# A change to a kernel

A Trainium2 kernel in raw Bass. Each change is traced through the code before it is run; then its result is given, and at the end why.

## The inputs

From the reference program:

~~~python
kernel_name = 'mk_gnn_resnorm_d1_gnn_r8_15c3ff'
~~~

The reference program's inputs, by name, type and shape:

~~~text
x: float32 [1250, 768]
src: int32 [41250]
dst: int32 [41250]
edge_weight1: float32 [41250, 1]
L0_gnn_W_ah: float32 [768, 768]
L0_gnn_b_ah: float32 [768]
L0_gnn_W0: float32 [768, 768]
L0_gnn_a_src0: float32 [4, 192]
L0_gnn_a_dst0: float32 [4, 192]
L0_gnn_b0: float32 [768]
L0_gnn_W1: float32 [768, 768]
L0_gnn_a_src1: float32 [4, 192]
L0_gnn_a_dst1: float32 [4, 192]
L0_gnn_b1: float32 [768]
L0_gnn_W2: float32 [768, 768]
L0_gnn_a_src2: float32 [4, 192]
L0_gnn_a_dst2: float32 [4, 192]
L0_gnn_b2: float32 [768]
L0_gnn_W_out: float32 [2304, 768]
L0_gnn_b_out: float32 [768]
~~~

## The kernel

This version passes the check below. Parts that the changes do not touch are left out, as marked.

~~~python
from contextlib import ExitStack
import concourse.bass as bass
from concourse import mybir
N, D = 1250, 768
LAYERS, HEADS = 3, 4
C = D // HEADS
EDGES = 41250
SLOPE = 0.2
EPS = 1e-05
PT = 125
NT = N // PT
KP = 128
KT = D // KP
LH = LAYERS * HEADS
CK = 3
CHUNKS = EDGES // (PT * CK)
FIELD = 7
DSLOTS = 4
SPARE = 8
AHEAD = CHUNKS + SPARE
BANK = 512
COLS = [(c, min(BANK, N - c)) for c in range(0, N, BANK)]
GROUPS = [(g, min(4, NT - g)) for g in range(0, NT, 4)]
HALF = D // 2
HW = C + 1
PAIRS = LH // 2
HI_FIRST = 3
HEAD_START = 3
FEAT = 6
EARLY = 2
U_AT = 3
PK = 2 * C // KP
OK = LAYERS * KT
PSLOTS = 4
XSLOTS = 2
VSLOTS = 5
NOBODY = -3.0e38
HUGE = 1.0e30
def gnn_program(nc, x, src, dst, W_ah, b_ah, W_all, a_all, b_all, W_out, b_out, out):
    f32, f32r, f16, bf16, i32 = mybir.dt.float32, mybir.dt.float32r, mybir.dt.float16, mybir.dt.bfloat16, mybir.dt.int32
    ALU, ACT, AX = mybir.AluOpType, mybir.ActivationFunctionType, mybir.AxisListType
    ds = bass.ds
    h_dram = nc.dram_tensor("h_dram", (LH, N, C), f32).ap()
    as_dram = nc.dram_tensor("as_dram", (LH, N), f32).ap()
    u_dram = nc.dram_tensor("u_dram", (2 * LH, N), f32).ap()
    xs_dram = nc.dram_tensor("xs_dram", (NT, KP, OK, PT), f32).ap()
    with ExitStack() as ctx:
        def sb(name, shape, dt=f32):
            return ctx.enter_context(nc.sbuf_tensor(name, shape, dt))
        def sem(name):
            return ctx.enter_context(nc.semaphore(name))
        at = {}
        def region(name, words):
            at[name] = -(-nc.sbuf_base // 32) * 32
            return sb(name, [128, words])
        R_CNT = region("R_CNT", NT * N + 4)
        R_CNTT = region("R_CNTT", NT * N + 4)
        R_SMALL = region("R_SMALL", 4072)
        R_HOUT = region("R_HOUT", 2 * D)
        R_X1 = region("R_X1", 7592)
        R_W = region("R_W", OK * D)
        assert at["R_SMALL"] == at["R_CNTT"] + 4 * (NT * N + 4)
        def rounded(name, region, start, shape):
            return nc.alloc_sbuf_tensor_at(name, [128, *shape], f32r, offset=at[region] + 4 * start)
        def view(region, start, rows, shape, dt=f32):
            size = 1
            for s in shape:
                size *= s
            words = size * (2 if dt in (f16, bf16) else 4) // 4
            v = region[0:rows, start:start + words]
            if dt != f32:
                v = v.bitcast(dt)
            names = "abcd"[:len(shape)]
            if len(shape) > 1:
                v = v.rearrange(f"p ({' '.join(names)}) -> p {' '.join(names)}",
                                **dict(zip(names[1:], shape[1:])))
            return v, start + words
        cnt, _ = view(R_CNT, 0, PT, (NT, N))
        cntT, _ = view(R_CNTT, 0, PT, (NT, N))
# ... lines 80 to 86 left out
        x1T, _ = view(R_X1, 0, KP, (KT, N))
        xin, _ = view(R_CNTT, 0, PT, (NT, D))
        Wv, o = view(R_SMALL, 0, KP, (VSLOTS, D))
        Wa, _ = view(R_SMALL, o, KP, (2, C), bf16)
        W_ah_sb, o = view(R_W, 0, KP, (KT, D))
        xT, _ = view(R_W, o, KP, (KT, N))
        W_sb, _ = view(R_W, 0, KP, (LAYERS, KT, D))
        Wo_sb, _ = view(R_W, 0, KP, (OK, D))
        src1h, o = view(R_SMALL, 0, PT, (CK, N), f16)
        dst1h, o = view(R_SMALL, o, PT, (2, CK, 128), f16)
        diag, o = view(R_SMALL, o, PT, (2 * N - PT + 1,), f16)
        nodes, _ = view(R_SMALL, o, PT, (N,), f16)
        dist, _ = view(R_X1, o_dist, PT, (DSLOTS, CK, PT))
        asB, o = view(R_SMALL, 0, PT, (2, N))
        masked, _ = view(R_SMALL, o, PT, (2, N), bf16)
        z, _ = view(R_SMALL, 2 * N, PT, (2, NT, LH))
        uB, o = view(R_CNT, 0, PT, (2, 2, N))
        expo, o = view(R_CNT, o, PT, (XSLOTS, N))
        prob, _ = view(R_CNT, o, PT, (PSLOTS, N))
        hB, _ = view(R_SMALL, 0, PT, (2, NT, HW))
        att, o = view(R_X1, 0, PT, (NT, 2 * C))
        xsT, _ = view(R_X1, o, KP, (PK, N))
        Wo_hi = rounded("Wo_hi", "R_CNTT", 0, (OK, D))
        Wo_lo = rounded("Wo_lo", "R_W", 0, (OK, D))
        xs_first, _ = view(R_CNT, 0, KP, (OK, PT))
        xs_raw = [view(R_CNT, 9508, KP, (OK, PT))[0], view(R_CNT, 2 * N, KP, (OK, PT))[0]]
        xs_hi = [rounded("xs_hi0", "R_X1", 0, (OK, PT)), rounded("xs_hi1", "R_CNT", 5000, (OK, PT))]
        xs_lo = [rounded("xs_lo0", "R_X1", 2256, (OK, PT)), rounded("xs_lo1", "R_CNT", 5000 + 2256, (OK, PT))]
        early = OK - PK
        xres, _ = view(R_HOUT, 0, PT, (2, D))
        yt, o = view(R_SMALL, OK * D - NT * N - 4, PT, (2, D))
        boB, _ = view(R_SMALL, o, PT, (D,))
        yo, _ = view(R_X1, 2 * 2256, PT, (2, D))
        h_outs, _ = view(R_HOUT, 0, 128, (2, D))
        h_out = h_outs[0:PT]
        aB = h_outs
        ident = sb("ident", [128, 128])
        ident16 = diag[:, N - PT:N]
        zero16 = diag[:, 0:PT]
        before = sb("before", [NT, NT])
        u_place = sb("u_place", [128, NT * 2 * LH])
        u = u_place[0:PT].rearrange("p (t h) -> p t h", t=NT)
        V = u_place[:, 0:KT * 2 * LH].rearrange("p (k h) -> p k h", k=KT)
        asad = sb("asad", [PT, NT, 2 * LH])
        s08 = sb("s08", [PT, NT, LH])
        s02 = sb("s02", [PT, NT, LH])
        amax = sb("amax", [PT, NT, LH])
        asadT = h_outs[0:2 * LH].rearrange("p a f -> p (a f)")[:, 0:N]
# ... lines 135 to 143 left out
        mv = sb("mv", [PT, 2, 2])
        rstd = sb("rstd", [PT, 2, 2])
        epsc = sb("epsc", [PT, 1])
        uT, _ = view(R_SMALL, 0, 2 * LH, (N,))
        ps = ctx.enter_context(nc.psum_tensor("ps", [128, 8 * BANK], f32))
        bank = lambda b: ps[:, b * BANK:(b + 1) * BANK]
        def out_at(q, t):
            return t * 256 + (3 * BANK if q == 1 and t >= 4 else 0)
        OWN_FIRST = list(range(4, NT)) + list(range(4))
        names = """edges_in x_in wah_in small_in consts_made edges_f edgesT_ps edgesT_sb reach_sb reachT_ps
            ab_sb rows_ps table_sb xT_ps xT_even xT_odd dst_ready dist_done onehot_ready onehot_free acc_ready acc_free
            v_made x1_ps x1_sb asad_ps asadT_ps asadT_sb as_stored
            cntT_ps cntT_sb masked_done max_made mask_ready scores_ready b_pair_sb uT_ps uT_sb u_stored
            w_in h_ps h_sb x_ready exp_done p_ready p_used hB_ones
            rsum_sb rinv_sb out_evac attT_ps attT_sb xs_stored xs_free u_used wo_in
            first_in late_hi late_lo bo_in wo_hi wo_used wo_lo xs_hi xs_lo res_used y_ps y_sum stat_done std_done yo_ready chain pchain amax_done""".split()
        S = {n: sem(n) for n in names}
        asB_in = [sem("asB_in0"), sem("asB_in1")]
        h_stored = [sem("h_stored0"), sem("h_stored1")]
        uB_in = [sem("uB_in0"), sem("uB_in1")]
# ... lines 164 to 170 left out
        def chunks_of(eng, b):
            v = eng.value_load(table[0:1, ds(b, 1)], min_val=SPARE << 2 * FIELD,
                               max_val=(AHEAD + CHUNKS * NT + 1 << 2 * FIELD) - 1)
            n = 1 << FIELD
            return eng.snap(v % n), eng.snap(v // n % n), eng.snap(v // (n * n))
        @block.sync
        def _(sp):
            sp.dma_start(e_int[:, 0], dst.rearrange("(c k e) -> c k e", k=CK, e=PT)).then_inc(S["edges_in"], 16)
            sp.dma_start(e_int[:, 1], src.rearrange("(c k e) -> c k e", k=CK, e=PT)).then_inc(S["edges_in"], 16)
            sp.dma_start(xin, x.rearrange("(t p) f -> p t f", p=PT)).then_inc(S["x_in"], 16)
            sp.dma_start(W_ah_sb, W_ah.rearrange("(k p) f -> p k f", p=KP)).then_inc(S["wah_in"], 16)
            sp.dma_start(b_ah_sb[:], b_ah).then_inc(S["small_in"], 16)
            sp.dma_start(b_all_sb[:], b_all).then_inc(S["small_in"], 16)
            sp.wait_ge(S["acc_ready"], NT)
            for l in range(LAYERS):
                if l > 0:
                    sp.wait_ge(S["v_made"], 2 * HEADS * KT * l)
                sp.dma_start(aB.rearrange("p w f -> p (w f)"),
                             a_all[l:l + 1].rearrange("l w f -> l (w f)").broadcast_to((KP, 2 * D))).then_inc(a_in[l], 16)
                for k in range(KT):
                    i = KT * l + k
                    if i >= VSLOTS:
                        sp.wait_ge(S["v_made"], 2 * HEADS * (i - VSLOTS + 1))
                    sp.dma_start(Wv[:, i % VSLOTS], W_all[l, k * KP:(k + 1) * KP]).then_inc(wv_in[i % VSLOTS], 16)
            sp.wait_ge(S["x1_ps"], KT)
            for l in range(LAYERS):
                sp.dma_start(W_sb[:, l], W_all[l].rearrange("(k p) f -> p k f", p=KP)).then_inc(S["w_in"], 16)
                if l == 0:
                    sp.wait_ge(S["asadT_sb"], 1)
                    sp.dma_start(as_dram, asadT[0:LH]).then_inc(S["as_stored"], 16)
                    sp.wait_ge(S["as_stored"], 16)
                    for hh in range(2):
                        sp.dma_start(asB[:, hh], as_dram[hh:hh + 1].broadcast_to((PT, N))).then_inc(asB_in[hh], 16)
                if l + 1 < LAYERS:
                    sp.wait_ge(S["w_in"], 16 * (l + 1))
            for hh in range(2, LH):
                sp.wait_ge(S["max_made"], NT * (hh - 1))
                sp.dma_start(asB[:, hh % 2], as_dram[hh:hh + 1].broadcast_to((PT, N))).then_inc(asB_in[hh % 2], 16)
            sp.wait_ge(S["uT_sb"], len(GROUPS))
            sp.dma_start(u_dram, uT).then_inc(S["u_stored"], 16)
            sp.wait_ge(S["u_stored"], 16)
            uu = u_dram.rearrange("(w h) n -> h w n", w=2)
            def load_u(p, q):
                sp.dma_start(uB[:, q], uu[ds(2 * p + q, 1)].broadcast_to((PT, 2, N))).then_inc(uB_in[q], 16)
            def load_h(p, q):
                sp.dma_start(hB[:, q, :, 0:C], h_dram[ds(2 * p + q, 1)].rearrange("o (t n) c -> n (o t) c", n=PT)
                             ).then_inc(hB_in[q], 16)
            for q in range(2):
                load_u(0, q)
            sp.wait_ge(h_stored[0], 16 * (NT // 2 + 1))
            sp.wait_ge(h_stored[1], 16 * (NT // 2 + 1))
            sp.wait_ge(S["hB_ones"], 1)
            for q in range(2):
                load_h(0, q)
            sp.wait_ge(h_stored[0], 16 * (LAYERS * NT // 2 + 1))
            sp.wait_ge(h_stored[1], 16 * (LAYERS * NT // 2 + 1))
            with sp.Fori(1, PAIRS) as p:
                for q in range(2):
                    sp.wait_ge(S["u_used"], 2 * p + q - 1)
                    load_u(p, q)
                    sp.wait_ge(S["p_used"], PSLOTS + NT * (2 * p + q - 1))
                    load_h(p, q)
            sp.wait_ge(S["xs_stored"], 16 * PK * (PAIRS - 1))
            sp.wait_ge(S["u_used"], LH - 1)
            sp.dma_start(xs_first[:, 0:early], xs_dram[0, :, 0:early]).then_inc(S["first_in"], 16)
            sp.wait_ge(S["u_used"], LH)
            sp.dma_start(xs_raw[1][:, 0:early], xs_dram[1, :, 0:early]).then_inc(xs_in[1], 16)
            def load_xs(t):
                if t >= 3:
                    sp.wait_ge(S["xs_hi"], t - 2)
                    sp.wait_ge(S["xs_lo"], t - 2)
                sp.dma_start(xs_raw[t % 2], xs_dram[t]).then_inc(xs_in[t % 2], 16)
            def load_res(t):
                if t >= 2:
                    sp.wait_ge(S["res_used"], t - 1)
                sp.dma_start(xres[:, t % 2], x[t * PT:(t + 1) * PT]).then_inc(res_in[t % 2], 16)
            def store(t):
                sp.wait_ge(S["yo_ready"], t + 1)
                sp.dma_start(out[t * PT:(t + 1) * PT], yo[:, t % 2]).then_inc(out_stored[t % 2], 16)
# ... lines 250 to 265 left out
        def _(pool):
            n = [0]
            def link(ins):
                n[0] += 1
                ins.then_inc(S["pchain"], 1)
                pool.wait_ge(S["pchain"], n[0])
# ... lines 272 to 287 left out
            nc.gpsimd.iota(chunkno[:, 1:2], pattern=[[0, 1]], base=1, channel_multiplier=1,
                           allow_small_or_imprecise_dtypes=True).then_inc(S["consts_made"], 1)
            pool.wait_ge(S["u_stored"], 16)
            nc.gpsimd.memset(hB[:, :, :, C:HW], 1.0).then_inc(S["hB_ones"], 1)
            pool.wait_ge(S["p_used"], PSLOTS + NT)
            pool.dma_start(Wo_sb, W_out.rearrange("(k p) f -> p k f", p=KP)).then_inc(S["wo_in"], 16)
            pool.sem_inc(S["xs_free"], 1)
            with pool.Fori(0, PAIRS) as p:
                for k in range(PK):
                    pool.wait_ge(S["attT_sb"], 9 * p + 3 * k + 4)
                    pool.dma_start(xs_dram.rearrange("t p k n -> p k t n")[:, ds(PK * p + k, 1)],
                                   xsT[:, k].rearrange("p (o t n) -> p o t n", o=1, n=PT)).then_inc(S["xs_stored"], 16)
                pool.wait_ge(S["xs_stored"], 16 * PK * (p + 1))
                pool.sem_inc(S["xs_free"], 1)
        @block.scalar
        def _(act):
# ... lines 304 to 306 left out
            def distances(b, c, g):
                act.wait_ge(S["dst_ready"], g + 1)
                act.wait_ge(S["edgesT_sb"], 2)
                for k in range(CK):
                    nc.scalar.activation(dist[:, ds(g % DSLOTS, 1), k], nodes[:, ds(b * PT, PT)].rearrange("p (o n) -> p o n", o=1),
                                         ACT.Abs, bias=edgeT[:, 0, k, ds(c, 1)], scale=-1.0).then_inc(S["dist_done"], 1)
# ... lines 313 to 325 left out
            def counts_out(b2, half):
                act.wait_ge(S["acc_ready"], 2 * b2 + half + 1)
                nc.scalar.copy(cnt[:, ds(2 * b2 + half, 1)],
                               ps[0:PT, half * 3 * BANK:half * 3 * BANK + N].rearrange("p (o n) -> p o n", o=1)
                               ).then_inc(S["acc_free"], 1)
# ... lines 331 to 339 left out
            for i in range(0, KT * len(GROUPS), 2):
                k, (g, w) = i // len(GROUPS), GROUPS[i % len(GROUPS)]
                act.wait_ge(S["xT_ps"], i + 1)
                nc.scalar.copy(xT[:, k, g * PT:(g + w) * PT], bank(4 + i % 4)[:, 0:w * PT]).then_inc(S["xT_even"], 1)
            act.wait_ge(S["small_in"], 32)
            for step in range(KT * KT):
# ... lines 346 to 350 left out
                if step % KT == KT - 1:
                    m = step // KT
                    act.wait_ge(S["x1_ps"], m + 1)
                    o = (m % 2) * 3 * BANK
                    nc.scalar.activation(x1T[:, m], ps[:, o:o + N], ACT.Relu, bias=b_ah_sb[:, m:m + 1]
                                         ).then_inc(S["x1_sb"], 1)
            act.wait_ge(S["v_made"], 2 * HEADS * KT * LAYERS)
            act.wait_ge(S["asadT_ps"], 1)
            nc.scalar.copy(asadT, ps[0:2 * LH, 0:N]).then_inc(S["asadT_sb"], 1)
            act.wait_ge(S["as_stored"], 16)
            act.wait_ge(S["asad_ps"], 1)
            act.sem_inc(h_stored[0], 16)
            act.sem_inc(h_stored[1], 16)
            def h_tile(l, t):
                act.wait_ge(S["h_ps"], NT * l + t + 1)
                act.wait_ge(h_stored[t % 2], 16 * (NT // 2 * l + t // 2 + 1))
                nc.scalar.copy(h_out[:, t % 2].rearrange("p (c f) -> p c f", c=2),
                               ps[0:PT, (t % 2) * 2 * BANK:(t % 2 + 1) * 2 * BANK]
                               .rearrange("p (c f) -> p c f", c=2)[:, :, 0:HALF]).then_inc(S["h_sb"], 1)
                act.wait_ge(S["h_sb"], NT * l + t + 3)
                act.dma_start(h_dram.rearrange("(l h) n c -> n l h c", l=LAYERS)[t * PT:(t + 1) * PT, ds(l, 1)],
                              h_out[:, t % 2].rearrange("p (o h c) -> p o h c", o=1, h=HEADS)
                              ).then_inc(h_stored[t % 2], 16)
            def exp_tile(p, r):
                p, r = p + r // (2 * NT), r % (2 * NT)
                n = 2 * NT * p + r
                act.wait_ge(S["x_ready"], n + 1)
                act.wait_ge(S["p_used"], n + 1)
                act.wait_ge(S["scores_ready"], 1)
                nc.scalar.activation(prob[:, r % PSLOTS], expo[:, r % XSLOTS], ACT.Exp,
                                     bias=s02[:, r % NT, ds(2 * p + r // NT, 1)]).then_inc(S["exp_done"], 1)
            act.sem_inc(S["exp_done"], XSLOTS)
            act.sem_inc(S["out_evac"], NT + 1)
            act.sem_inc(S["attT_sb"], 1)
            with act.Fori(0, LAYERS - 1) as l:
                for t in range(NT):
                    h_tile(l, t)
            for t in range(NT):
                h_tile(LAYERS - 1, t)
                if t >= NT - PSLOTS // 2:
                    exp_tile(0, 2 * (t - (NT - PSLOTS // 2)))
                    exp_tile(0, 2 * (t - (NT - PSLOTS // 2)) + 1)
                if t == U_AT:
                    for i, (g, w) in enumerate(GROUPS):
                        act.wait_ge(S["uT_ps"], i + 1)
                        nc.scalar.copy(uT[:, g * PT:(g + w) * PT], bank(5 + i)[0:2 * LH, 0:w * PT]
                                       ).then_inc(S["uT_sb"], 1)
            def head_out(p, q):
                act.wait_ge(S["rinv_sb"], 2 * p + q + 1)
                if q == 0:
                    act.wait_ge(S["attT_ps"], 9 * p + 1)
                for t in range(NT):
                    o = out_at(q, t)
                    nc.scalar.activation(att[:, t, q * C:(q + 1) * C], ps[0:PT, o:o + C], ACT.Copy,
                                         scale=rinv[:, q, t:t + 1]).then_inc(S["out_evac"], 1)
            def features(p, k):
                if k == 0:
                    act.wait_ge(S["xs_free"], p + 1)
                    nc.scalar.copy(b_pair[:], b_all_sb[:, ds(PK * p, PK)]).then_inc(S["b_pair_sb"], 1)
                    act.wait_ge(S["b_pair_sb"], p + 1)
                for i, (g, w) in enumerate(GROUPS):
                    act.wait_ge(S["attT_ps"], 9 * p + 3 * k + i + 2)
                    nc.scalar.activation(xsT[:, k, g * PT:(g + w) * PT], bank(5 + i)[:, 0:w * PT], ACT.Relu,
                                         bias=b_pair[:, k:k + 1]).then_inc(S["attT_sb"], 1)
            def pair(p, last):
                for r in range(NT, 2 * NT if last else 3 * NT):
                    exp_tile(p, r)
                    if r == NT + EARLY:
                        head_out(p, 0)
                    if r == 2 * NT + EARLY:
                        head_out(p, 1)
                    if not last and r >= 3 * NT - PK:
                        features(p, r - (3 * NT - PK))
                if last:
                    act.wait_ge(S["p_ready"], LH * NT)
                    act.wait_ge(S["wo_in"], 16)
                    for k in range(HI_FIRST):
                        round_wo(k)
                    head_out(p, 1)
                    for k in range(PK):
                        features(p, k)
            def round_wo(k):
                nc.scalar.copy(Wo_hi[:, k], Wo_sb[:, k]).then_inc(S["wo_hi"], 1)
            for r in range(PSLOTS, NT):
                exp_tile(0, r)
            with act.Fori(0, PAIRS - 1) as p:
                pair(p, False)
            pair(PAIRS - 1, True)
            act.wait_ge(xs_in[1], 16)
            act.wait_ge(S["p_used"], PSLOTS + LH * NT)
            nc.scalar.copy(xs_hi[1][:, 0:early], xs_raw[1][:, 0:early]).then_inc(S["xs_hi"], 1)
            act.wait_ge(S["attT_sb"], 9 * PAIRS + 1)
            nc.scalar.copy(xs_hi[1][:, early:OK], xsT[:, :, PT:2 * PT]).then_inc(S["late_hi"], 1)
            for k in range(HI_FIRST, OK):
                round_wo(k)
            for t in range(NT):
                if 2 <= t + 1 < NT:
# ... lines 448 to 450 left out
                    act.wait_ge(xs_in[(t + 1) % 2], 16 * ((t + 2) // 2 if t % 2 == 0 else (t + 1) // 2))
                    nc.scalar.copy(xs_hi[(t + 1) % 2][:], xs_raw[(t + 1) % 2]).then_inc(S["xs_hi"], 1)
                act.wait_ge(S["stat_done"], t + 1)
                nc.scalar.activation(rstd[:, t % 2, 0:1], mv[:, t % 2, 1:2], ACT.Sqrt, bias=epsc[:, 0:1]).then_inc(S["std_done"], 1)
        @block.vector
        def _(dve):
            n = [0]
            def link(ins):
                n[0] += 1
                ins.then_inc(S["chain"], 1)
                dve.wait_ge(S["chain"], n[0])
# ... lines 462 to 504 left out
            for i in range(1, KT * len(GROUPS), 2):
                k, (g, w) = i // len(GROUPS), GROUPS[i % len(GROUPS)]
                dve.wait_ge(S["xT_ps"], i + 1)
                nc.vector.tensor_copy(xT[:, k, g * PT:(g + w) * PT], bank(4 + i % 4)[:, 0:w * PT]).then_inc(S["xT_odd"], 1)
            for l in range(LAYERS):
                dve.wait_ge(a_in[l], 16)
                for k in range(KT):
                    i = KT * l + k
                    dve.wait_ge(wv_in[i % VSLOTS], 16 * (i // VSLOTS + 1))
                    for w in range(2):
                        for h in range(HEADS):
                            m = 2 * HEADS * i + HEADS * w + h
                            col = w * LH + l * HEADS + h
                            if m >= 2:
                                dve.wait_ge(S["v_made"], m - 1)
                            nc.vector.tensor_tensor_reduce(out=Wa[:, m % 2], in0=Wv[:, i % VSLOTS, h * C:(h + 1) * C],
                                                           in1=aB[:, w, h * C:(h + 1) * C], scale=1.0, scalar=0.0,
                                                           op0=ALU.mult, op1=ALU.add, accum_out=V[:, k, col:col + 1]
                                                           ).then_inc(S["v_made"], 1)
            dve.wait_ge(S["cntT_ps"], NT * len(GROUPS))
            for b in range(NT):
                nc.vector.tensor_scalar(cnt[:, b], cnt[:, b], 0.0, NOBODY, ALU.is_equal, ALU.mult
                                        ).then_inc(S["mask_ready"], 1)
            dve.wait_ge(S["asad_ps"], 1)
            link(nc.vector.tensor_copy(asad[:], bank(7)[0:PT, 0:NT * 2 * LH].rearrange("p (t h) -> p t h", t=NT)))
            nc.vector.tensor_scalar(s08[:], asad[:, :, 0:LH], 1.0 - SLOPE, None, ALU.mult)
            link(nc.vector.tensor_scalar(s02[:], asad[:, :, 0:LH], SLOPE, None, ALU.mult))
            dve.sem_inc(S["scores_ready"], 1)
            dve.wait_ge(S["mask_ready"], NT)
            for hh in range(LH):
                dve.wait_ge(asB_in[hh % 2], 16 * (hh // 2 + 1))
                for b in range(NT):
                    i = NT * hh + b
                    if i >= 2:
                        dve.wait_ge(S["max_made"], i - 1)
                    nc.vector.tensor_tensor_reduce(out=masked[:, i % 2], in0=cnt[:, b], in1=asB[:, hh % 2], scale=1.0,
                                                   scalar=NOBODY, op0=ALU.add, op1=ALU.max,
                                                   accum_out=amax[:, b, hh:hh + 1]).then_inc(S["max_made"], 1)
            dve.wait_ge(S["max_made"], LH * NT)
            ad = asad[:, :, LH:2 * LH]
            link(nc.vector.tensor_tensor(z[:, 0], amax[:], ad, ALU.add))
# ... lines 546 to 550 left out
            dve.sem_inc(S["amax_done"], 1)
            def exponent_tile(p, r):
# ... lines 553 to 555 left out
                if r % NT == 0:
                    dve.wait_ge(uB_in[q], 16 * p + 16)
                dve.wait_ge(S["exp_done"], n + 1)
                nc.vector.scalar_tensor_tensor(out=expo[:, r % XSLOTS], in0=uB[:, q, 0],
                                               scalar=s08[:, r % NT, ds(2 * p + q, 1)], in1=uB[:, q, 1],
                                               op0=ALU.add, op1=ALU.max).then_inc(S["x_ready"], 1)
                if r % NT == NT - 1:
                    dve.wait_ge(S["x_ready"], n + 1)
                    dve.sem_inc(S["u_used"], 1)
            def weight_tile(p, r):
                p, r = p + r // (2 * NT), r % (2 * NT)
                dve.wait_ge(S["exp_done"], 2 * NT * p + r + XSLOTS + 1)
                nc.vector.scalar_tensor_tensor(out=prob[:, r % PSLOTS], in0=prob[:, r % PSLOTS], scalar=HUGE,
                                               in1=cntT[:, r % NT], op0=ALU.min, op1=ALU.mult
                                               ).then_inc(S["p_ready"], 1)
            def invert(p, q):
                dve.wait_ge(S["p_used"], 2 * NT * p + NT * (q + 1) + PSLOTS)
                dve.wait_ge(S["out_evac"], NT * (2 * p + q + 1) + 1)
                for t0, t1 in ((0, 4), (4, NT)):
                    o = out_at(q, t0)
                    ins = nc.vector.tensor_scalar(rsum[:, q, t0:t1], ps[0:PT, o:o + (t1 - t0) * 256]
                                                  .rearrange("p (t w) -> p t w", w=256)[:, :, C], 1e-16, None, ALU.add)
                ins.then_inc(S["rsum_sb"], 1)
                dve.wait_ge(S["rsum_sb"], 2 * p + q + 1)
                nc.vector.reciprocal(rinv[:, q], rsum[:, q]).then_inc(S["rinv_sb"], 1)
            def pair(p, last):
                for r in range(EARLY + 1, (2 * NT if last else 2 * NT + EARLY + 1)):
                    if not (last and r + XSLOTS >= 2 * NT):
                        exponent_tile(p, r + XSLOTS)
                    weight_tile(p, r)
                    if r == NT + EARLY:
                        invert(p, 0)
                invert(p, 1)
# ... lines 589 to 596 left out
            def rest_wo(k):
                dve.wait_ge(S["wo_hi"], k + 1)
                dve.wait_ge(S["wo_used"], k + 1)
                nc.vector.tensor_tensor(Wo_lo[:, k], Wo_sb[:, k], Wo_hi[:, k].bitcast(f32), ALU.subtract
                                        ).then_inc(S["wo_lo"], 1)
            def rest_xs(t):
                dve.wait_ge(S["xs_hi"], t)
                nc.vector.tensor_tensor(xs_lo[t % 2][:], xs_raw[t % 2], xs_hi[t % 2][:].bitcast(f32), ALU.subtract
                                        ).then_inc(S["xs_lo"], 1)
# ... lines 606 to 642 left out
        def _(pe):
# ... lines 644 to 701 left out
            for m in range(KT):
                if m >= 2:
                    pe.wait_ge(S["x1_sb"], m - 1)
                for k in range(KT):
# ... lines 706 to 709 left out
                    if k == KT - 1:
                        ins.then_inc(S["x1_ps"], 1)
                    step = KT * m + k
                    if step < NT * len(GROUPS):
# ... lines 714 to 719 left out
                        ins.then_inc(S["cntT_ps"], 1)
            pe.wait_ge(S["x1_sb"], KT)
            pe.wait_ge(S["v_made"], 2 * HEADS * KT * LAYERS)
            for k in range(KT):
                for o, w in COLS:
                    ins = mm(ps[0:2 * LH, o:o + w], V[:, k], x1T[:, k, o:o + w], start=(k == 0), stop=(k == KT - 1))
            ins.then_inc(S["asadT_ps"], 1)
            pe.wait_ge(S["cntT_sb"], NT * len(GROUPS))
            pe.wait_ge(S["asadT_sb"], 1)
            for t in range(NT):
                ins = nc.tensor.transpose(bank(7)[0:PT, t * 2 * LH:(t + 1) * 2 * LH], asadT[:, t * PT:(t + 1) * PT],
                                          ident[0:2 * LH, 0:2 * LH])
            ins.then_inc(S["asad_ps"], 1)
            pe.sem_inc(S["h_sb"], 2)
            pe.sem_inc(S["p_used"], PSLOTS)
            def h_layer(l, last):
                pe.wait_ge(S["w_in"], 16 * (l + 1))
                for t in range(NT):
                    pe.wait_ge(S["h_sb"], NT * l + t + 1)
                    for k in range(KT):
                        for c in range(2):
                            o = (t % 2 * 2 + c) * BANK
                            ins = mm(ps[0:PT, o:o + HALF].rearrange("p (o f) -> p o f", o=1), x1T[:, k, t * PT:(t + 1) * PT],
                                     W_sb[:, ds(l, 1), k, c * HALF:(c + 1) * HALF],
                                     start=(k == 0), stop=(k == KT - 1))
                    ins.then_inc(S["h_ps"], 1)
                    if last and t == U_AT:
                        pe.wait_ge(S["amax_done"], 1)
                        for i, (g, w) in enumerate(GROUPS):
                            for tt in range(w):
                                ins = nc.tensor.transpose(bank(5 + i)[0:2 * LH, tt * PT:(tt + 1) * PT], u[:, g + tt],
                                                          ident[0:PT, 0:PT])
                            ins.then_inc(S["uT_ps"], 1)
            with pe.Fori(0, LAYERS - 1) as l:
                h_layer(l, False)
            h_layer(LAYERS - 1, True)
            pe.wait_ge(S["uT_sb"], len(GROUPS))
            pe.wait_ge(S["h_sb"], 2 + LAYERS * NT)
            pe.sem_inc(S["attT_ps"], 1)
            def tile(p, r):
                p, r = p + r // (2 * NT), r % (2 * NT)
                q, j = r // NT, r % NT
                if j == 0:
                    pe.wait_ge(hB_in[q], 16 * p + 16)
                pe.wait_ge(S["p_ready"], 2 * NT * p + r + 1)
                for t in OWN_FIRST:
                    if j == 0 and t == 4:
                        pe.wait_ge(S["out_evac"], NT * (2 * p + q) + 1)
                        if q == 1:
                            pe.wait_ge(S["attT_sb"], 9 * p + 1)
                    if j == 0 and t in (0, 2):
                        pe.wait_ge(S["out_evac"], NT * (2 * p + q) + t + 3)
                    o = out_at(q, t)
                    ins = mm(ps[0:PT, o:o + HW], prob[:, r % PSLOTS, t * PT:(t + 1) * PT], hB[:, q, j],
                             start=(j == 0 and t % 2 == 0), stop=(j == NT - 1), skip_group_check=True)
                ins.then_inc(S["p_used"], 1)
            def features(p, k):
                if k == 0:
                    pe.wait_ge(S["out_evac"], NT * (2 * p + 3) + 1)
                for i, (g, w) in enumerate(GROUPS):
                    if k > 0:
                        pe.wait_ge(S["attT_sb"], 9 * p + 3 * (k - 1) + i + 2)
                    else:
                        pe.wait_ge(S["attT_sb"], 9 * p + 1)
                    for t in range(w):
                        ins = nc.tensor.transpose(bank(5 + i)[:, t * PT:(t + 1) * PT],
                                                  att[:, g + t, k * KP:(k + 1) * KP], ident[0:PT, 0:PT])
                    ins.then_inc(S["attT_ps"], 1)
            def pair(p, last):
                for r in range(FEAT, 2 * NT if last else 2 * NT + FEAT):
                    tile(p, r)
                    if r >= 2 * NT + FEAT - PK:
                        features(p, r - (2 * NT + FEAT - PK))
# ... lines 793 to 832 left out
_OUT = (N, D)
def kernel(**inputs):
# ... lines 835 to 852 left out
    args = [nc.dram_tensor(k, v.shape, mybir.dt.from_np(v.dtype), kind="ExternalInput").ap()
            for k, v in arrays.items()]
    args.append(nc.dram_tensor("out_0", _OUT, mybir.dt.float32, kind="ExternalOutput").ap())
# ... lines 856 to 859 left out
~~~

## The check

Each version is built for the chip and then run in the instruction-level simulator with its race detector on. The run must end, and the outputs must be finite and agree with the reference within bounds. A version can fail by a data race, a semaphore race, a deadlock, NaN or inf, wrong values, a read of memory that it has not written, or a refusal by the build. The simulator fills memory that was never written with NaN and refuses most reads of bytes that still belong to an earlier tile.

## Change 1, to the kernel above

~~~diff
--- before.py
+++ after.py
@@ -24,6 +24,7 @@
 HALF = D // 2
 HW = C + 1
 PAIRS = LH // 2
+PARTS = 2 * LAYERS
 HI_FIRST = 3
 HEAD_START = 3
 FEAT = 6
@@ -40,7 +41,7 @@
     f32, f32r, f16, bf16, i32 = mybir.dt.float32, mybir.dt.float32r, mybir.dt.float16, mybir.dt.bfloat16, mybir.dt.int32
     ALU, ACT, AX = mybir.AluOpType, mybir.ActivationFunctionType, mybir.AxisListType
     ds = bass.ds
-    h_dram = nc.dram_tensor("h_dram", (LH, N, C), f32).ap()
+    h_dram = nc.dram_tensor("h_dram", (N, LH, C), f32).ap()
     as_dram = nc.dram_tensor("as_dram", (LH, N), f32).ap()
     u_dram = nc.dram_tensor("u_dram", (2 * LH, N), f32).ap()
     xs_dram = nc.dram_tensor("xs_dram", (NT, KP, OK, PT), f32).ap()
@@ -60,6 +61,8 @@
         R_X1 = region("R_X1", 7592)
         R_W = region("R_W", OK * D)
         assert at["R_SMALL"] == at["R_CNTT"] + 4 * (NT * N + 4)
+        def up8(words):
+            return -(-words // 8) * 8
         def rounded(name, region, start, shape):
             return nc.alloc_sbuf_tensor_at(name, [128, *shape], f32r, offset=at[region] + 4 * start)
         def view(region, start, rows, shape, dt=f32):
@@ -90,33 +93,43 @@
         Wa, _ = view(R_SMALL, o, KP, (2, C), bf16)
         W_ah_sb, o = view(R_W, 0, KP, (KT, D))
         xT, _ = view(R_W, o, KP, (KT, N))
-        W_sb, _ = view(R_W, 0, KP, (LAYERS, KT, D))
         Wo_sb, _ = view(R_W, 0, KP, (OK, D))
         src1h, o = view(R_SMALL, 0, PT, (CK, N), f16)
         dst1h, o = view(R_SMALL, o, PT, (2, CK, 128), f16)
         diag, o = view(R_SMALL, o, PT, (2 * N - PT + 1,), f16)
         nodes, _ = view(R_SMALL, o, PT, (N,), f16)
         dist, _ = view(R_X1, o_dist, PT, (DSLOTS, CK, PT))
-        asB, o = view(R_SMALL, 0, PT, (2, N))
-        masked, _ = view(R_SMALL, o, PT, (2, N), bf16)
-        z, _ = view(R_SMALL, 2 * N, PT, (2, NT, LH))
-        uB, o = view(R_CNT, 0, PT, (2, 2, N))
-        expo, o = view(R_CNT, o, PT, (XSLOTS, N))
-        prob, _ = view(R_CNT, o, PT, (PSLOTS, N))
+        mask, o = view(R_W, 0, PT, (NT, N), bf16)
+        asB, o_slot = view(R_W, o, PT, (2, N))
+        masked, _ = view(R_SMALL, KT * HALF, PT, (2, N), bf16)
+        z, _ = view(R_SMALL, KT * HALF + N, PT, (2, NT, LH))
+        uT, _ = view(R_SMALL, KT * HALF, 2 * LH, (N,))
+        x1_hi = rounded("x1_hi", "R_CNT", 0, (KT, N))
+        x1_lo = rounded("x1_lo", "R_X1", 0, (KT, N))
+        w_raw, _ = view(R_SMALL, 0, KP, (KT, HALF))
+        wb = up8(o_slot)
+        Wl_hi = [rounded("Wl_hi0", "R_CNT", up8(KT * N), (KT, HALF)), rounded("Wl_hi1", "R_W", wb, (KT, HALF))]
+        Wl_lo = [rounded("Wl_lo0", "R_CNT", up8(KT * N) + KT * HALF, (KT, HALF)),
+                 rounded("Wl_lo1", "R_W", wb + KT * HALF, (KT, HALF))]
+        uB1, o = view(R_CNT, 0, PT, (2, N))
+        prob, o = view(R_CNT, o, PT, (PSLOTS, N))
+        uB0, o = view(R_CNT, o, PT, (2, N))
+        uB = [uB0, uB1]
+        expo, _ = view(R_CNT, o, PT, (XSLOTS, N))
         hB, _ = view(R_SMALL, 0, PT, (2, NT, HW))
         att, o = view(R_X1, 0, PT, (NT, 2 * C))
         xsT, _ = view(R_X1, o, KP, (PK, N))
         Wo_hi = rounded("Wo_hi", "R_CNTT", 0, (OK, D))
         Wo_lo = rounded("Wo_lo", "R_W", 0, (OK, D))
-        xs_first, _ = view(R_CNT, 0, KP, (OK, PT))
-        xs_raw = [view(R_CNT, 9508, KP, (OK, PT))[0], view(R_CNT, 2 * N, KP, (OK, PT))[0]]
-        xs_hi = [rounded("xs_hi0", "R_X1", 0, (OK, PT)), rounded("xs_hi1", "R_CNT", 5000, (OK, PT))]
-        xs_lo = [rounded("xs_lo0", "R_X1", 2256, (OK, PT)), rounded("xs_lo1", "R_CNT", 5000 + 2256, (OK, PT))]
+        xs_first, _ = view(R_CNT, KT * N, KP, (OK, PT))
+        xs_raw = [view(R_CNT, KT * N + OK * PT, KP, (OK, PT))[0], view(R_CNT, 0, KP, (OK, PT))[0]]
+        xs_hi = [rounded("xs_hi0", "R_X1", 0, (OK, PT)), rounded("xs_hi1", "R_CNT", up8(2 * N), (OK, PT))]
+        xs_lo = [rounded("xs_lo0", "R_X1", up8(OK * PT), (OK, PT)), rounded("xs_lo1", "R_CNT", up8(2 * N) + up8(OK * PT), (OK, PT))]
         early = OK - PK
         xres, _ = view(R_HOUT, 0, PT, (2, D))
         yt, o = view(R_SMALL, OK * D - NT * N - 4, PT, (2, D))
         boB, _ = view(R_SMALL, o, PT, (D,))
-        yo, _ = view(R_X1, 2 * 2256, PT, (2, D))
+        yo, _ = view(R_X1, 2 * up8(OK * PT), PT, (2, D))
         h_outs, _ = view(R_HOUT, 0, 128, (2, D))
         h_out = h_outs[0:PT]
         aB = h_outs
@@ -144,7 +157,6 @@
         mv = sb("mv", [PT, 2, 2])
         rstd = sb("rstd", [PT, 2, 2])
         epsc = sb("epsc", [PT, 1])
-        uT, _ = view(R_SMALL, 0, 2 * LH, (N,))
         ps = ctx.enter_context(nc.psum_tensor("ps", [128, 8 * BANK], f32))
         bank = lambda b: ps[:, b * BANK:(b + 1) * BANK]
         def out_at(q, t):
@@ -152,9 +164,9 @@
         OWN_FIRST = list(range(4, NT)) + list(range(4))
         names = """edges_in x_in wah_in small_in consts_made edges_f edgesT_ps edgesT_sb reach_sb reachT_ps
             ab_sb rows_ps table_sb xT_ps xT_even xT_odd dst_ready dist_done onehot_ready onehot_free acc_ready acc_free
-            v_made x1_ps x1_sb asad_ps asadT_ps asadT_sb as_stored
+            v_made x1_ps x1_sb asad_ps asadT_sb as_stored
             cntT_ps cntT_sb masked_done max_made mask_ready scores_ready b_pair_sb uT_ps uT_sb u_stored
-            w_in h_ps h_sb x_ready exp_done p_ready p_used hB_ones
+            x1_hi x1_lo x1_used w_in w_hi w_lo h_ps h_sb x_ready exp_done p_ready p_used hB_ones
             rsum_sb rinv_sb out_evac attT_ps attT_sb xs_stored xs_free u_used wo_in
             first_in late_hi late_lo bo_in wo_hi wo_used wo_lo xs_hi xs_lo res_used y_ps y_sum stat_done std_done yo_ready chain pchain amax_done""".split()
         S = {n: sem(n) for n in names}
@@ -192,36 +204,47 @@
                     if i >= VSLOTS:
                         sp.wait_ge(S["v_made"], 2 * HEADS * (i - VSLOTS + 1))
                     sp.dma_start(Wv[:, i % VSLOTS], W_all[l, k * KP:(k + 1) * KP]).then_inc(wv_in[i % VSLOTS], 16)
+            def load_w(n):
+                if n > 0:
+                    sp.wait_ge(S["w_lo"], n)
+                sp.dma_start(w_raw, W_all[n // 2].rearrange("(k p) f -> p k f", p=KP)
+                             [:, :, n % 2 * HALF:(n % 2 + 1) * HALF]).then_inc(S["w_in"], 16)
+            def load_as(hh):
+                if hh >= 2:
+                    sp.wait_ge(S["max_made"], NT * (hh - 1))
+                sp.dma_start(asB[:, hh % 2], as_dram[hh:hh + 1].broadcast_to((PT, N))).then_inc(asB_in[hh % 2], 16)
+            sp.wait_ge(S["v_made"], 2 * HEADS * KT * LAYERS)
+            load_w(0)
             sp.wait_ge(S["x1_ps"], KT)
-            for l in range(LAYERS):
-                sp.dma_start(W_sb[:, l], W_all[l].rearrange("(k p) f -> p k f", p=KP)).then_inc(S["w_in"], 16)
-                if l == 0:
-                    sp.wait_ge(S["asadT_sb"], 1)
-                    sp.dma_start(as_dram, asadT[0:LH]).then_inc(S["as_stored"], 16)
-                    sp.wait_ge(S["as_stored"], 16)
-                    for hh in range(2):
-                        sp.dma_start(asB[:, hh], as_dram[hh:hh + 1].broadcast_to((PT, N))).then_inc(asB_in[hh], 16)
-                if l + 1 < LAYERS:
-                    sp.wait_ge(S["w_in"], 16 * (l + 1))
+            sp.wait_ge(S["asadT_sb"], 1)
+            sp.dma_start(as_dram, asadT[0:LH]).then_inc(S["as_stored"], 16)
+            load_w(1)
+            sp.wait_ge(S["as_stored"], 16)
+            load_as(0)
+            load_as(1)
+            load_w(2)
             for hh in range(2, LH):
-                sp.wait_ge(S["max_made"], NT * (hh - 1))
-                sp.dma_start(asB[:, hh % 2], as_dram[hh:hh + 1].broadcast_to((PT, N))).then_inc(asB_in[hh % 2], 16)
+                load_as(hh)
+                if hh % 2 and 2 + hh // 2 < PARTS:
+                    load_w(2 + hh // 2)
             sp.wait_ge(S["uT_sb"], len(GROUPS))
             sp.dma_start(u_dram, uT).then_inc(S["u_stored"], 16)
             sp.wait_ge(S["u_stored"], 16)
             uu = u_dram.rearrange("(w h) n -> h w n", w=2)
             def load_u(p, q):
-                sp.dma_start(uB[:, q], uu[ds(2 * p + q, 1)].broadcast_to((PT, 2, N))).then_inc(uB_in[q], 16)
+                sp.dma_start(uB[q], uu[ds(2 * p + q, 1)].broadcast_to((PT, 2, N))).then_inc(uB_in[q], 16)
             def load_h(p, q):
-                sp.dma_start(hB[:, q, :, 0:C], h_dram[ds(2 * p + q, 1)].rearrange("o (t n) c -> n (o t) c", n=PT)
+                sp.dma_start(hB[:, q, :, 0:C].rearrange("n t (o c) -> n t o c", o=1), h_dram.rearrange("(t n) h c -> n t h c", n=PT)[:, :, ds(2 * p + q, 1)]
                              ).then_inc(hB_in[q], 16)
-            for q in range(2):
-                load_u(0, q)
+            sp.wait_ge(S["h_ps"], NT * (PARTS - 1))
+            load_u(0, 0)
             sp.wait_ge(h_stored[0], 16 * (NT // 2 + 1))
             sp.wait_ge(h_stored[1], 16 * (NT // 2 + 1))
             sp.wait_ge(S["hB_ones"], 1)
             for q in range(2):
                 load_h(0, q)
+            sp.wait_ge(S["h_ps"], NT * PARTS)
+            load_u(0, 1)
             sp.wait_ge(h_stored[0], 16 * (LAYERS * NT // 2 + 1))
             sp.wait_ge(h_stored[1], 16 * (LAYERS * NT // 2 + 1))
             with sp.Fori(1, PAIRS) as p:
@@ -288,6 +311,7 @@
             nc.gpsimd.iota(chunkno[:, 1:2], pattern=[[0, 1]], base=1, channel_multiplier=1,
                            allow_small_or_imprecise_dtypes=True).then_inc(S["consts_made"], 1)
             pool.wait_ge(S["u_stored"], 16)
+            pool.wait_ge(S["w_lo"], PARTS)
             nc.gpsimd.memset(hB[:, :, :, C:HW], 1.0).then_inc(S["hB_ones"], 1)
             pool.wait_ge(S["p_used"], PSLOTS + NT)
             pool.dma_start(Wo_sb, W_out.rearrange("(k p) f -> p k f", p=KP)).then_inc(S["wo_in"], 16)
@@ -354,23 +378,38 @@
                     o = (m % 2) * 3 * BANK
                     nc.scalar.activation(x1T[:, m], ps[:, o:o + N], ACT.Relu, bias=b_ah_sb[:, m:m + 1]
                                          ).then_inc(S["x1_sb"], 1)
+            def round_w(n, slot):
+                act.wait_ge(S["w_in"], 16 * n + 16)
+                nc.scalar.copy(Wl_hi[slot][:], w_raw).then_inc(S["w_hi"], 1)
+            act.wait_ge(S["mask_ready"], NT - KT)
+            round_w(0, 0)
+            act.wait_ge(S["x1_sb"], KT)
+            for m in range(KT):
+                act.wait_ge(S["mask_ready"], NT - KT + m + 1)
+                nc.scalar.copy(x1_hi[:, m], x1T[:, m]).then_inc(S["x1_hi"], 1)
             act.wait_ge(S["v_made"], 2 * HEADS * KT * LAYERS)
-            act.wait_ge(S["asadT_ps"], 1)
+            act.wait_ge(S["x1_used"], KT)
             nc.scalar.copy(asadT, ps[0:2 * LH, 0:N]).then_inc(S["asadT_sb"], 1)
             act.wait_ge(S["as_stored"], 16)
             act.wait_ge(S["asad_ps"], 1)
             act.sem_inc(h_stored[0], 16)
             act.sem_inc(h_stored[1], 16)
-            def h_tile(l, t):
-                act.wait_ge(S["h_ps"], NT * l + t + 1)
-                act.wait_ge(h_stored[t % 2], 16 * (NT // 2 * l + t // 2 + 1))
-                nc.scalar.copy(h_out[:, t % 2].rearrange("p (c f) -> p c f", c=2),
-                               ps[0:PT, (t % 2) * 2 * BANK:(t % 2 + 1) * 2 * BANK]
-                               .rearrange("p (c f) -> p c f", c=2)[:, :, 0:HALF]).then_inc(S["h_sb"], 1)
-                act.wait_ge(S["h_sb"], NT * l + t + 3)
-                act.dma_start(h_dram.rearrange("(l h) n c -> n l h c", l=LAYERS)[t * PT:(t + 1) * PT, ds(l, 1)],
-                              h_out[:, t % 2].rearrange("p (o h c) -> p o h c", o=1, h=HEADS)
-                              ).then_inc(h_stored[t % 2], 16)
+            def h_part(l, c, last):
+                for t in range(NT):
+                    i, slot = 5 * c + t // 2, (5 * c + t // 2) % 2
+                    act.wait_ge(S["h_ps"], NT * (2 * l + c) + t + 1)
+                    if t % 2 == 0:
+                        act.wait_ge(h_stored[slot], 16 * (NT // 2 * l + i // 2 + 1))
+                    nc.scalar.copy(h_out[:, slot, t % 2 * HALF:(t % 2 + 1) * HALF],
+                                   bank((2 * c + t) % 4)[0:PT, 0:HALF]).then_inc(S["h_sb"], 1)
+                    if t % 2:
+                        act.wait_ge(S["h_sb"], NT * (2 * l + c) + t + 5)
+                        act.dma_start(h_dram.rearrange("(t p) (m h) c -> p t m (h c)", p=PT, h=2)
+                                      [:, t - 1:t + 1, ds(2 * l + c, 1)],
+                                      h_out[:, slot].rearrange("p (t o f) -> p t o f", t=2, o=1)
+                                      ).then_inc(h_stored[slot], 16)
+                    if t == 0 and not (last and c == 1):
+                        round_w(2 * l + c + 1, 1 - c)
             def exp_tile(p, r):
                 p, r = p + r // (2 * NT), r % (2 * NT)
                 n = 2 * NT * p + r
@@ -383,18 +422,13 @@
             act.sem_inc(S["out_evac"], NT + 1)
             act.sem_inc(S["attT_sb"], 1)
             with act.Fori(0, LAYERS - 1) as l:
-                for t in range(NT):
-                    h_tile(l, t)
-            for t in range(NT):
-                h_tile(LAYERS - 1, t)
-                if t >= NT - PSLOTS // 2:
-                    exp_tile(0, 2 * (t - (NT - PSLOTS // 2)))
-                    exp_tile(0, 2 * (t - (NT - PSLOTS // 2)) + 1)
-                if t == U_AT:
-                    for i, (g, w) in enumerate(GROUPS):
-                        act.wait_ge(S["uT_ps"], i + 1)
-                        nc.scalar.copy(uT[:, g * PT:(g + w) * PT], bank(5 + i)[0:2 * LH, 0:w * PT]
-                                       ).then_inc(S["uT_sb"], 1)
+                for c in range(2):
+                    h_part(l, c, False)
+            for c in range(2):
+                h_part(LAYERS - 1, c, True)
+            for i, (g, w) in enumerate(GROUPS):
+                act.wait_ge(S["uT_ps"], i + 1)
+                nc.scalar.copy(uT[:, g * PT:(g + w) * PT], bank(5 + i)[0:2 * LH, 0:w * PT]).then_inc(S["uT_sb"], 1)
             def head_out(p, q):
                 act.wait_ge(S["rinv_sb"], 2 * p + q + 1)
                 if q == 0:
@@ -431,7 +465,7 @@
                         features(p, k)
             def round_wo(k):
                 nc.scalar.copy(Wo_hi[:, k], Wo_sb[:, k]).then_inc(S["wo_hi"], 1)
-            for r in range(PSLOTS, NT):
+            for r in range(NT):
                 exp_tile(0, r)
             with act.Fori(0, PAIRS - 1) as p:
                 pair(p, False)
@@ -522,22 +556,37 @@
                                                            op0=ALU.mult, op1=ALU.add, accum_out=V[:, k, col:col + 1]
                                                            ).then_inc(S["v_made"], 1)
             dve.wait_ge(S["cntT_ps"], NT * len(GROUPS))
-            for b in range(NT):
-                nc.vector.tensor_scalar(cnt[:, b], cnt[:, b], 0.0, NOBODY, ALU.is_equal, ALU.mult
+            dve.wait_ge(S["x1_ps"], KT)
+            for b in list(range(KT, NT)) + list(range(KT)):
+                nc.vector.tensor_scalar(mask[:, b], cnt[:, b], 0.0, NOBODY, ALU.is_equal, ALU.mult
                                         ).then_inc(S["mask_ready"], 1)
+            def rest_w(n):
+                dve.wait_ge(S["w_hi"], n + 1)
+                nc.vector.tensor_tensor(Wl_lo[n % 2][:], w_raw, Wl_hi[n % 2][:].bitcast(f32), ALU.subtract
+                                        ).then_inc(S["w_lo"], 1)
+            rest_w(0)
+            for m in range(KT):
+                dve.wait_ge(S["x1_hi"], m + 1)
+                dve.wait_ge(S["x1_used"], m + 1)
+                nc.vector.tensor_tensor(x1_lo[:, m], x1T[:, m], x1_hi[:, m].bitcast(f32), ALU.subtract
+                                        ).then_inc(S["x1_lo"], 1)
             dve.wait_ge(S["asad_ps"], 1)
             link(nc.vector.tensor_copy(asad[:], bank(7)[0:PT, 0:NT * 2 * LH].rearrange("p (t h) -> p t h", t=NT)))
             nc.vector.tensor_scalar(s08[:], asad[:, :, 0:LH], 1.0 - SLOPE, None, ALU.mult)
             link(nc.vector.tensor_scalar(s02[:], asad[:, :, 0:LH], SLOPE, None, ALU.mult))
             dve.sem_inc(S["scores_ready"], 1)
             dve.wait_ge(S["mask_ready"], NT)
+            dve.wait_ge(S["v_made"], 2 * HEADS * KT * LAYERS)
+            rest_w(1)
             for hh in range(LH):
                 dve.wait_ge(asB_in[hh % 2], 16 * (hh // 2 + 1))
+                if hh % 2 == 0 and 0 < hh // 2 < PARTS - 1:
+                    rest_w(hh // 2 + 1)
                 for b in range(NT):
                     i = NT * hh + b
                     if i >= 2:
                         dve.wait_ge(S["max_made"], i - 1)
-                    nc.vector.tensor_tensor_reduce(out=masked[:, i % 2], in0=cnt[:, b], in1=asB[:, hh % 2], scale=1.0,
+                    nc.vector.tensor_tensor_reduce(out=masked[:, i % 2], in0=mask[:, b], in1=asB[:, hh % 2], scale=1.0,
                                                    scalar=NOBODY, op0=ALU.add, op1=ALU.max,
                                                    accum_out=amax[:, b, hh:hh + 1]).then_inc(S["max_made"], 1)
             dve.wait_ge(S["max_made"], LH * NT)
@@ -556,8 +605,8 @@
                 if r % NT == 0:
                     dve.wait_ge(uB_in[q], 16 * p + 16)
                 dve.wait_ge(S["exp_done"], n + 1)
-                nc.vector.scalar_tensor_tensor(out=expo[:, r % XSLOTS], in0=uB[:, q, 0],
-                                               scalar=s08[:, r % NT, ds(2 * p + q, 1)], in1=uB[:, q, 1],
+                nc.vector.scalar_tensor_tensor(out=expo[:, r % XSLOTS], in0=uB[q][:, 0],
+                                               scalar=s08[:, r % NT, ds(2 * p + q, 1)], in1=uB[q][:, 1],
                                                op0=ALU.add, op1=ALU.max).then_inc(S["x_ready"], 1)
                 if r % NT == NT - 1:
                     dve.wait_ge(S["x_ready"], n + 1)
@@ -723,38 +772,40 @@
             for k in range(KT):
                 for o, w in COLS:
                     ins = mm(ps[0:2 * LH, o:o + w], V[:, k], x1T[:, k, o:o + w], start=(k == 0), stop=(k == KT - 1))
-            ins.then_inc(S["asadT_ps"], 1)
+                ins.then_inc(S["x1_used"], 1)
             pe.wait_ge(S["cntT_sb"], NT * len(GROUPS))
             pe.wait_ge(S["asadT_sb"], 1)
             for t in range(NT):
                 ins = nc.tensor.transpose(bank(7)[0:PT, t * 2 * LH:(t + 1) * 2 * LH], asadT[:, t * PT:(t + 1) * PT],
                                           ident[0:2 * LH, 0:2 * LH])
             ins.then_inc(S["asad_ps"], 1)
-            pe.sem_inc(S["h_sb"], 2)
+            pe.sem_inc(S["h_sb"], 4)
             pe.sem_inc(S["p_used"], PSLOTS)
-            def h_layer(l, last):
-                pe.wait_ge(S["w_in"], 16 * (l + 1))
+            pe.wait_ge(S["x1_hi"], KT)
+            pe.wait_ge(S["x1_lo"], KT)
+            def h_part(l, c):
+                pe.wait_ge(S["w_hi"], 2 * l + c + 1)
+                pe.wait_ge(S["w_lo"], 2 * l + c + 1)
                 for t in range(NT):
-                    pe.wait_ge(S["h_sb"], NT * l + t + 1)
+                    pe.wait_ge(S["h_sb"], NT * (2 * l + c) + t + 1)
                     for k in range(KT):
-                        for c in range(2):
-                            o = (t % 2 * 2 + c) * BANK
-                            ins = mm(ps[0:PT, o:o + HALF].rearrange("p (o f) -> p o f", o=1), x1T[:, k, t * PT:(t + 1) * PT],
-                                     W_sb[:, ds(l, 1), k, c * HALF:(c + 1) * HALF],
-                                     start=(k == 0), stop=(k == KT - 1))
+                        for n, (xx, ww) in enumerate(((x1_hi, Wl_hi), (x1_hi, Wl_lo), (x1_lo, Wl_hi))):
+                            ins = mm(bank((2 * c + t) % 4)[0:PT, 0:HALF], xx[:, k, t * PT:(t + 1) * PT], ww[c][:, k],
+                                     start=(k == 0 and n == 0), stop=(k == KT - 1 and n == 2))
                     ins.then_inc(S["h_ps"], 1)
-                    if last and t == U_AT:
-                        pe.wait_ge(S["amax_done"], 1)
-                        for i, (g, w) in enumerate(GROUPS):
-                            for tt in range(w):
-                                ins = nc.tensor.transpose(bank(5 + i)[0:2 * LH, tt * PT:(tt + 1) * PT], u[:, g + tt],
-                                                          ident[0:PT, 0:PT])
-                            ins.then_inc(S["uT_ps"], 1)
             with pe.Fori(0, LAYERS - 1) as l:
-                h_layer(l, False)
-            h_layer(LAYERS - 1, True)
+                for c in range(2):
+                    h_part(l, c)
+            for c in range(2):
+                h_part(LAYERS - 1, c)
+            pe.wait_ge(S["amax_done"], 1)
+            for i, (g, w) in enumerate(GROUPS):
+                for tt in range(w):
+                    ins = nc.tensor.transpose(bank(5 + i)[0:2 * LH, tt * PT:(tt + 1) * PT], u[:, g + tt],
+                                              ident[0:PT, 0:PT])
+                ins.then_inc(S["uT_ps"], 1)
             pe.wait_ge(S["uT_sb"], len(GROUPS))
-            pe.wait_ge(S["h_sb"], 2 + LAYERS * NT)
+            pe.wait_ge(S["h_sb"], 4 + PARTS * NT)
             pe.sem_inc(S["attT_ps"], 1)
             def tile(p, r):
                 p, r = p + r // (2 * NT), r % (2 * NT)
~~~

### Trace

1. The diff, in order.
- `PARTS` = 6. `h_dram` becomes (N, LH, C).
- Layout: a bf16 `mask` and `asB` move to R_W. `masked`, `z`, `uT` shift inside R_SMALL. `x1_hi`, `x1_lo`, `w_raw`, `Wl_hi`/`Wl_lo` are new. `uB`, `prob`, `expo` and the xs buffers move in R_CNT.
- Semaphores: `asadT_ps` goes; `x1_hi x1_lo x1_used w_hi w_lo` come.
- SP: `load_w`, `load_as`, the `load_u`/`load_h` order and access patterns.
- Pool: a wait on `w_lo`.
- ACT: `round_w`, the `x1_hi` copies, `h_part`, later uT copies and exps.
- DVE: masks, `rest_w`, `x1_lo`. PE: `x1_used`, three-term `h_part` on banks 0-3, uT transposes after the h parts.

2. Words in R_W (18*768 = 13824): `mask` 0..6250, `asB` 6250..8750, `wb` = 8752, `Wl_hi1` to 11056, `Wl_lo1` to 13360. It fits. W_ah and xT lay at 0..12108. Masks wait `dve.wait_ge(S["x1_ps"], KT)`, `asB` and slot-1 weights come after `asadT_sb`, so the matmuls reading them are done.

3. Words in R_CNT (12504): `x1_hi` 0..7500, `Wl_hi0` 7504..9808, `Wl_lo0` 9808..12112. These cover `cnt`. Could a mask read come after the overwrite? Masks run b = 6,7,8,9,0..5. `mask_ready` >= 4 frees 7500..12500 before `round_w(0, 0)`. `x1_hi[:, m]` covers exactly cnt slot m and waits for 4+m+1, the increment of mask m. The PE reads of cnt ended at `cntT_ps` before the first mask. Closed.

4. `x1_lo` lies in place on `x1T`. Its DVE write waits `x1_hi` >= m+1 (ACT has read chunk m) and `x1_used` >= m+1. PE increments the latter after the three COLS of k = m; the Trainium skill says matmuls complete in program order. The input and output are the same addresses in an exact overlap, two-input at one element per cycle in fp32, so no shifted overlap arises. No later reader wants raw x1T.

5. R_SMALL: `w_raw` 0..2304, `masked` 2304..3554, `z` 3554..3794, `uT` 2304..3554. Wv/Wa end at 4032. `load_w(0)` follows `v_made` = 144, and DVE also waits for it before `masked`. `uT` is written after `uT_ps`, which follows `amax_done`, so `masked` is dead. hB covers 0..3860; its ones wait `u_stored` and `w_lo` >= 6, and `load_h` waits `hB_ones`. Every `w_raw` read is then over.

6. Does the weight chain lock? `load_w(0)` is free after `v_made`. ACT rounds, DVE `rest_w(0)` gives `w_lo` = 1, and `load_w(1)` goes. PE part 0 needs `w_hi`, `w_lo` >= 1 and all x1 chunks. ACT at part 0, t=0 passes `h_ps` >= 1, then `round_w(1, 1)` needs `w_in` 32: present. DVE `rest_w(1)` stands before the hh loop, giving `w_lo` = 2; SP has already put out `load_as(0)` and `load_as(1)`, then `load_w(2)`.

7. A middle trip: SP does `load_as(2)` at `max_made` 10 and `load_as(3)` at 20, then `load_w(3)` at `w_lo` 3. DVE at hh=2 has its asB and does `rest_w(2)`, needing `w_hi` 3, from ACT part 1 t=0 with `w_in` 48 and `h_ps` 11. Part 1 needs `w_lo` 2, already there. `load_as(4)` waits behind `load_w(3)`; DVE reaches hh=4 only after hh=3, whose asB is loaded. The last: hh=8 gives `rest_w(5)`, and `load_w(5)` stood after `load_as(7)`. The orders agree with no cycle. Each load waits for the earlier part's `w_lo`, so `w_in` has one DMA in flight.

8. Weight slots: `round_w(2l+c+1, 1-c)` runs after `h_ps` >= 10(2l+c)+1, when PE has finished part 2l+c-1, the previous user. `rest_w(n)` follows `w_hi` n+1, so its Wl_lo write is ordered too. n%2 equals c of part n.

9. h PSUM: banks follow 0,1,2,3,0,1,2,3,0,1 for c=0 and 2,3,0,...,3 for c=1: tile index mod 4. With 4 initial increments, PE tile i waits `h_sb` >= i+1, meaning copy i-4 is complete: the same bank. The final wait of 64 is 4+60. ACT incremented bank 0-2's `asadT_sb` before PE entered. Closed by `pe.wait_ge(S["asadT_sb"], 1)`.

10. h_out: pair i = 5c + t//2, slot i%2; c=0 gives 0,1,0,1,0 and c=1 gives 1,0,1,0,1. The wait 16(5l + i//2 + 1) equals the initial 16 plus all earlier stores of that slot, so one is in flight per semaphore. Last pair: l=2, i=9 waits 240; total 256, which matches SP's 16*(15+1). The store waits `h_sb` >= i_tile+5, both copies done. The first overwrite of asadT follows `as_stored` and `asad_ps`.

11. Shapes: the store destination is [125, 2, 1, 384], source `p t o f` with t=2, o=1, f=384. Load: source [125, 10, 1, 192], destination the same after splitting `(o c)`. Column index 2l+c with two heads each gives heads 4l+2c, the column order of W. Could reads of heads 0 and 1 clash with layer-2 stores in flight? `h_stored` >= 96 on both covers layer 0; later stores touch other heads' bytes, interleaved but disjoint.

12. uB1 0..2500, prob 2500..7500, uB0 7500..10000, expo 10000..12500. `load_u(0, 0)` waits `h_ps` 50: part 5 uses slot 1 and x1_hi 0..7500, so uB0 and expo touch nothing live. `load_u(0, 1)` waits 60. prob is written by ACT after its own `h_ps` 60 wait. Loop: head 2p+q waits `u_used` 2p+q-1, freeing that slot's last head.

13. xs: `xs_first` 7500..9750 is uB0, free at `u_used` 11 because head 11 is on uB1. `xs_raw[1]` 0..2250 waits 12. `xs_hi1` 2504..4754 and `xs_lo1` 4760..7010 are over prob; ACT waits `p_used` 4+120 first. `xs_raw[0]` 9750..12000 is now over expo and a uB0 tail; its first load's neighbours are left out. `xs_first` and `xs_raw[0]` do not overlap.

14. uT now follows all h parts: PE waits `amax_done`, by which DVE has read bank 7; ACT has no work blocking the copies. Exps r = 0..9 follow; r=4 needs PE tile 0, which waits only `uT_sb`, `h_sb`, hB and `p_ready`. No cycle.

15. Values: -3e38 fits bf16. hi*hi + hi*lo + lo*hi drops only lo*lo. The f32r operands are written as f32r by ACT and DVE; `mm` itself is left out.

16. Nothing found fails. The riskiest access is the early `load_u(0, 0)` and expo over the weight slots, closed by `sp.wait_ge(S["h_ps"], NT * (PARTS - 1))`. What remains open is the unseen first `xs_raw[0]` load and `mm`. The forecast is a pass.

Verdict before the run: it passes the check (chance of passing: 80 in 100).

### Result

The version passed the check.

## Why change 1 passed

A near version failed with a data race:

~~~text
RaceCondition: Single-core race (core 0)
READ(R_X1) without proper synchronization with prior op WRITE(R_X1) which is Activation instruction #560, but this READ is only synchronized with Activation instructions through #557.
Prior Instruction I-1139 : ACT Activation wait:S[x1_ps]>=5 out=[dt.float32@R_X1_set+5000:[[7592, 128], [1, 1250]]] in=[dt.float32@ps_set:[[4096, 128], [1, 1250]], dt.float32@b_ah_sb_set+4:[[6, 128], [1, 1]], 1, 0] func=ActivationFunctionType.Relu  update:S[x1_sb]++1
Current Instruction I-1154 : ACT TensorCopy wait:S[mask_ready]>=9 out=[dt.float32r@x1_hi_49_set+5000:[[7500, 128], [1, 1250]]] in=[dt.float32@R_X1_set+5000:[[7592, 128], [1, 1250]]]  update:S[x1_hi]++1
~~~

From that version to this one:

~~~diff
--- before.py
+++ after.py
@@ -384,4 +384,5 @@
             act.wait_ge(S["mask_ready"], NT - KT)
             round_w(0, 0)
+            act.wait_ge(S["x1_sb"], KT)
             for m in range(KT):
                 act.wait_ge(S["mask_ready"], NT - KT + m + 1)
~~~

The weakest place is ACT reading back what ACT wrote. `nc.scalar.activation(x1T[:, m], ...)` fills each chunk, then `nc.scalar.copy(x1_hi[:, m], x1T[:, m])` reads it on the same engine. The rule comes from the message: program order on ACT does not count as synchronization, so the read needs a completed wait on the write. `act.wait_ge(S["x1_sb"], KT)` gives it, because all six Relu writes increment `x1_sb` on completion.

Without that line, only an indirect path remains. The copy waits on `mask_ready`. The masks follow `dve.wait_ge(S["x1_ps"], KT)`, and PE reaches its sixth `x1_ps` after `pe.wait_ge(S["x1_sb"], m - 1)` with m = 5, hence 4. That covers chunks 0 to 3 only.

The message fits. I-1154 reads `R_X1_set+5000`, which is 4 * 1250, chunk 4; its wait is `mask_ready]>=9`, which is 4 + 4 + 1. Its writer, I-1139, is Activation #560, and the read is synchronized only through #557, an earlier instruction that the printed lines do not identify. Chunk 5 would be open in the same way (not run).

The later in-place `x1_lo` write is held by `x1_hi` and `x1_used`. The simulator pass settles nothing about the chip.

The trace in hindsight. The outcome was reached without the central risk. Steps 3 and 4 order the overwriting of `cnt` and `x1T`, but no step asks whether the Relu writes are complete before the `x1_hi` copies read them; `act.wait_ge(S["x1_sb"], KT)` is never quoted.

Step 16 is false in "the early `load_u(0, 0)`", "closed by" the wait for `h_ps` 50. SP waits for `uT_sb` and `u_stored` first, and PE makes `uT_ps` only after all six parts, so `h_ps` is already 60 and that wait adds nothing. Step 14's "waits only" leaves out `out_evac`: tile 0 also waits for up to 5 of it, which ACT's seed of `NT + 1` = 11 meets. The other counts recompute correctly.

Steps 13 and 15 left open the first `xs_raw[0]` load and `mm`, both in left-out lines. The pass settles both for this check.

To carry over. When a change adds a read of a buffer on the engine that wrote it, find a semaphore wait or an explicit drain covering every chunk's write. A wait inherited through other engines may cover only the earlier chunks, here four of six.
